# A change to a kernel

A Trainium2 kernel in Tile. Each change is traced through the code before it is run; then its result is given, and at the end why.

## The inputs

From the reference program:

~~~python
kernel_name = 'mk_conv_preact_d4_conv_nchw192_6d5073'
~~~

The reference program's inputs, by name, type and shape:

~~~text
x: float32 [2, 192, 96, 96]
L0_conv_w_reduce: float32 [180, 192]
L0_conv_b_reduce: float32 [180]
L0_conv_w_offset: float32 [360, 180]
L0_conv_b_offset: float32 [360]
L0_conv_w_dcnw: float32 [180, 180, 3, 3]
L0_conv_b_dcnw: float32 [180]
L0_conv_w_dcnh: float32 [180, 180, 3, 3]
L0_conv_b_dcnh: float32 [180]
L0_conv_w_expand: float32 [192, 180]
L0_conv_b_expand: float32 [192]
L0_conv_w_attn: float32 [2, 180]
L0_conv_b_attn: float32 [2]
L1_conv_merge_w: float32 [192, 192, 1, 1]
L1_conv_merge_b: float32 [192]
L2_conv_Wk: float32 [192, 192]
L2_conv_Wv: float32 [192, 192]
L2_conv_Wr: float32 [192, 192]
L2_conv_Wo: float32 [192, 192]
L2_conv_ln_g: float32 [192]
L2_conv_ln_b: float32 [192]
L2_conv_w_decay: float32 [192]
L2_conv_u: float32 [192]
L3_conv_W_in: float32 [768, 192]
L3_conv_conv_w: float32 [384, 1, 4]
L3_conv_conv_b: float32 [384]
L3_conv_W_x: float32 [44, 384]
L3_conv_W_dt: float32 [384, 12]
L3_conv_b_dt: float32 [384]
L3_conv_A_log: float32 [384, 16]
L3_conv_D: float32 [384]
L3_conv_W_out: float32 [192, 384]
~~~

## The kernel

This version passes the check below. Parts that the changes do not touch are left out, as marked.

~~~python
from contextlib import ExitStack
import concourse.bass as bass
from concourse import mybir
from concourse.masks import make_identity
F32 = mybir.dt.float32
I32 = mybir.dt.int32
AF = mybir.ActivationFunctionType
ALU = mybir.AluOpType
AX = mybir.AxisListType
PSUM = bass.MemoryType.PSUM
DRAM = bass.MemoryType.DRAM
B, C, H, W = 2, 192, 96, 96
HW = H * W
P = 128
CH = 96
CM, MH = 180, 90
G, CG, KK = 10, 18, 9
NS = 2 * G * KK
# ... lines 19 to 36 left out
FEW = 4
N512 = HW // 512
KCH = -(-G * KK * CG // P)
EPS = 1e-5
# ... lines 41 to 46 left out
class Net:
    def __init__(self, tc, ctx, ins):
        self.tc, self.nc, self.ins = tc, tc.nc, ins
        nc = self.nc
        self.const = ctx.enter_context(tc.tile_pool(name="const", bufs=1))
        self.dram = ctx.enter_context(tc.tile_pool(name="dram", bufs=1, space=DRAM))
        self.ident = self.const.tile([P, P], F32, name="ident")
        make_identity(nc, self.ident)
        self.eps = self.const.tile([P, 1], F32, name="eps")
        nc.vector.memset(self.eps, EPS)
# ... lines 57 to 65 left out
    def gn(self, layer, b, stats):
# ... lines 67 to 69 left out
        with tc.tile_pool(name=f"gn{layer}{b}", bufs=1) as sm, tc.tile_pool(
            name=f"gnp{layer}{b}", bufs=1, space=PSUM
        ) as ps:
# ... lines 73 to 75 left out
            pm = ps.tile([CH, 2], F32, name="pm")
            nc.tensor.matmul(pm, self.gmat, mv[:, :, 0], start=True, stop=True)
            mean = sm.tile([CH, 2], F32, name="mean")
            nc.vector.tensor_copy(mean, pm)
# ... lines 80 to 83 left out
            pv = ps.tile([CH, 2], F32, name="pv")
            nc.tensor.matmul(pv, self.gmat, d, start=True, stop=True)
            sd = sm.tile([CH, 2], F32, name="sd")
            nc.scalar.activation(sd, pv, AF.Sqrt, bias=self.eps[:CH])
# ... lines 88 to 95 left out
    def stats_of(self, src, b, stats):
        nc, tc = self.nc, self.tc
        with tc.tile_pool(name=f"st{b}", bufs=4 - 2 * b) as sb:
# ... lines 99 to 107 left out
    def layer0(self, x, out):
        nc, tc, ins = self.nc, self.tc, self.ins
        new = [self.new_stats(1, b) for b in range(B)]
        with ExitStack() as ctx:
            wp = ctx.enter_context(tc.tile_pool(name="w0", bufs=1))
# ... lines 113 to 120 left out
            far = wp.tile([1, B], I32, name="far")
            sums = [self.dram.tile([2, CM], F32, name=f"sums_d{b}") for b in range(B)]
            with tc.tile_pool(name="wn0", bufs=1) as wn:
# ... lines 124 to 127 left out
                wall, bias = self.reduce_constants(wn, xp_d, o_d)
                with tc.tile_pool(name="r0", bufs=4) as sb, tc.tile_pool(
                    name="r0p", bufs=6, space=PSUM
                ) as ps:
# ... lines 132 to 134 left out
                    for i, _ in enumerate(
                        self.reduce0(
                            x[0], gns[0], wall, bias, xp_d[0], o_d[0], sb, ps, "pr", nc.scalar
# ... lines 138 to 144 left out
                with tc.tile_pool(name="r1", bufs=2) as sb:
                    aside = (x[1], gns[1], wall, bias, xp_d[1], o_d[1], sb)
                    self.near0(0, xp_d[0], o_d[0], u_d[0], f_d[0], sums[0], far, top[0], con, aside)
                self.near0(1, xp_d[1], o_d[1], u_d[1], f_d[1], sums[1], far, top[1], con)
            for b in range(B):
                rv = nc.values_load(far[0:1, b : b + 1], min_val=0, max_val=1)
                with tc.If(rv > 0):
                    self.far0(b, xp_d[b], o_d[b], f_d[b], sums[b])
            we = ctx.enter_context(tc.tile_pool(name="we0", bufs=1))
            wex = self.load(
                "w_exp", [MH, 2, C], ins["w_exp"].rearrange("(k p) o -> p k o", k=2), we
# ... lines 156 to 161 left out
            for b in range(B):
                few = (top[b], at_d, u_d[b], xp_d[b])
                self.expand0(b, x, out, f_d[b], sums[b], few, wex, bex, wat, bat, new[b])
        return new
    def reduce_constants(self, wn, xp_d, o_d):
        nc, tc, ins = self.nc, self.tc, self.ins
        wall = wn.tile([CH, 2, CM + 2 * NS], F32, name="wall")
        bias = wn.tile([P, CM + 2 * NS], F32, name="bias")
        with tc.tile_pool(name="wr0", bufs=1) as wr, tc.tile_pool(
            name="wrp0", bufs=2, space=PSUM
        ) as ps:
# ... lines 173 to 180 left out
            nc.vector.tensor_copy(
                bias[:, :CM].rearrange("p (e q c) -> p e q c", e=2, c=CG),
# ... lines 183 to 199 left out
            for k in range(2):
                back = wr.tile([MH, 2, CH], F32, name="back")
                for m in range(2):
                    pt = ps.tile([P, 2 * NS], F32, name="pt")
# ... lines 204 to 206 left out
                    nc.vector.tensor_copy(back[:, m], pt[:MH, :CH])
                pt = ps.tile([P, 2 * NS], F32, name="pt")
                for m in range(2):
                    nc.tensor.matmul(pt[:CH], back[:, m], woff[:, m], start=m == 0, stop=m == 1)
# ... lines 211 to 213 left out
            pt = ps.tile([P, 2 * NS], F32, name="pt")
            for m in range(2):
                nc.tensor.matmul(pt, many[:, m], woff[:, m], start=m == 0, stop=m == 1)
            nc.vector.tensor_copy(bias[:, CM:], pt)
# ... lines 218 to 241 left out
        return wall, bias
    def reduce0(self, x, gn, wall, bias, xp_d, o_d, sb, ps, name, queue):
# ... lines 244 to 250 left out
        for p0 in range(0, HW, P):
# ... lines 252 to 260 left out
            for i in range(2):
                pr = ps.tile([P, 512], F32, name=name)
                for k in range(2):
                    nc.tensor.matmul(
                        pr[:, :cut],
# ... lines 266 to 270 left out
                prs.append(pr)
            yield
            pr = prs[0]
            nc.vector.tensor_tensor(xk[:, :CM], pr[:, :CM], bias[:, :CM], ALU.add)
            nc.vector.tensor_tensor(
                xk[:, CW : CW + cut - CM], pr[:, CM:cut], bias[:, CM:cut], ALU.add
            )
            nc.vector.tensor_tensor(
                xk[:, CW + cut - CM :], prs[1][:, :cut], bias[:, cut:], ALU.add
# ... lines 280 to 297 left out
        at = (first + (a - 1) * W - 1) * 2 * NS + 3 * a * c
# ... lines 299 to 303 left out
    def near_constants(self, wn, at_d):
# ... lines 305 to 307 left out
        with tc.tile_pool(name="pl0", bufs=1) as tmp:
# ... lines 309 to 319 left out
            def count(out, v, step, n):
                nc.vector.memset(out, 0.0)
                for i in range(1, n):
                    nc.vector.tensor_scalar(ge, v, float(step * i), None, ALU.is_ge)
                    nc.vector.tensor_tensor(out, out, ge, ALU.add)
            raw = self.load("b_off", [P, 2 * NS], rows_of(ins["b_off"], P), tmp)
            at = tmp.tile([P, len(TILES), 4], F32, name="at")
            inner = tmp.tile([P, 2], F32, name="inner")
            whole = tmp.tile([P, 1], F32, name="whole")
            for kind, (rows, columns) in enumerate(TILES):
                row, column = at[:, kind, 0:1], at[:, kind, 2:3]
                count(row, lane, columns, rows)
                nc.vector.scalar_tensor_tensor(
                    column, row, float(-columns), lane, ALU.mult, ALU.add
                )
                for a, (v, n) in enumerate(((row, rows), (column, columns))):
                    first = at[:, kind, 2 * a + 1 : 2 * a + 2]
                    count(whole, v, PS, n // PS)
                    nc.vector.tensor_scalar(
                        first, whole, float(PS), float(-REACH), ALU.mult, ALU.add
# ... lines 340 to 358 left out
            nc.vector.memset(corner[:, 0, nt : nt + 3], float(W - 1))
            ramp(corner[:, 1, nt : nt + 3], [[32, 3]], -1)
            ramp(corner[:, 0, nt + 3 :], [[32, 4]], -1)
            nc.vector.memset(corner[:, 1, nt + 3 :], float(W - 1))
# ... lines 363 to 374 left out
        for w in range(WS):
            nc.vector.memset(step[:, w : w + 1], float(w))
# ... lines 377 to 407 left out
        for cv in range(2):
            for c in range(0, CM, CO):
                for half in range(2):
                    lo, hi = max(c, half * MH), min(c + CO, half * MH + MH)
                    if lo < hi:
                        nc.gpsimd.dma_start(
                            out=bo[cv * CO + lo - c : cv * CO + hi - c, c // CO : c // CO + 1],
                            in_=ins["b_dcn"][lo - half * MH : hi - half * MH, cv, half : half + 1],
# ... lines 416 to 418 left out
    def near0(self, b, xp_d, o_d, u_d, f_d, sums, far, top, con, aside=None):
        nc, tc = self.nc, self.tc
        with ExitStack() as ctx:
            sb = ctx.enter_context(tc.tile_pool(name=f"n0{b}", bufs=2))
            s1 = ctx.enter_context(tc.tile_pool(name=f"n0s{b}", bufs=1))
            ss = ctx.enter_context(tc.tile_pool(name=f"n0t{b}", bufs=3))
            s4 = ctx.enter_context(tc.tile_pool(name=f"n0u{b}", bufs=3))
            sv = ctx.enter_context(tc.tile_pool(name=f"n0v{b}", bufs=3))
            sh = ctx.enter_context(tc.tile_pool(name=f"n0h{b}", bufs=3))
            pst = ctx.enter_context(tc.tile_pool(name=f"n0q{b}", bufs=5, space=PSUM))
            psf = ctx.enter_context(tc.tile_pool(name=f"n0f{b}", bufs=1, space=PSUM))
            tot = s1.tile([P, NO, STRIPS + 1], F32, name="tot")
            lst = s1.tile([P, NT, 8], F32, name="lst")
            origin = FRAME - REACH
            def positions(kind, tile, y0, x0):
# ... lines 434 to 458 left out
                away = s1.tile([P, 2, NS], F32, name="away")
                nc.scalar.activation(away, u, AF.Abs, bias=con["mid"])
                yield
                out = s1.tile([P, NS], F32, name="out")
# ... lines 463 to 468 left out
            def hats(u, l, ng):
# ... lines 470 to 481 left out
                nc.scalar.activation(hs, hs, AF.Relu, bias=con["ones"], scale=-1.0)
# ... lines 483 to 505 left out
            def turn(sp):
# ... lines 507 to 510 left out
                    pt = pst.tile([P, 512], F32, name="pt").rearrange("p (s w) -> p s w", w=LT)
# ... lines 512 to 526 left out
            def sample(sts, xw, l, kind, parts, patches):
# ... lines 528 to 538 left out
                for i in range(min(4, len(patches))):
                    j = i % together
                    if j == 0:
                        pvs = [pst.tile([P, 512], F32, name="pt") for e in range(2)]
                    for h in range(nh):
                        win, r0, c0, nr, ncol, _, _ = patches[4 * h + i]
                        w = n * nr * ncol
                        for q in range(2):
# ... lines 547 to 549 left out
                            for e in range(2):
                                nc.tensor.matmul(
# ... lines 552 to 555 left out
                                    )[:, s0 : s0 + n, r0 : r0 + nr, c0 : c0 + ncol],
# ... lines 557 to 624 left out
            def done(i, fa, ed):
                first = 8 * i - 2
                lo, hi = max(first, 0), min(first + 8, H)
                r0, n = lo - first, hi - lo
                nc.vector.tensor_tensor(
                    fa[:, :, r0 : r0 + n, W:],
                    fa[:, :, r0 : r0 + n, W:],
# ... lines 632 to 634 left out
                rows = fa[:, :, r0 : r0 + n, 2 : 2 + W]
# ... lines 636 to 651 left out
            fa = s1.tile([P, 3, 10, W + 4], F32, name="fa")
            nc.gpsimd.memset(fa, 0.0)
            ed = s1.tile([P, 3, H + 4, 4], F32, name="ed")
# ... lines 655 to 694 left out
            ctx.enter_context(
# ... lines 696 to 729 left out
            sts = {0: [turn(sps[0]), turn(sps[1])]}
# ... lines 731 to 745 left out
            for k, (n, l) in enumerate(stages):
# ... lines 747 to 761 left out
                if k + 1 < len(stages):
                    sts[k + 1] = [turn(sps[turned])]
# ... lines 764 to 767 left out
                if l == 0:
# ... lines 769 to 771 left out
                    half = parts[1] * parts[2]
                    main, more = (
                        v[:, : parts[0] * m * half].rearrange("p (h s n) -> p h s n", s=m, n=half)
# ... lines 775 to 784 left out
                if two:
                    sts[k + 1].append(turn(sps[turned]))
# ... lines 787 to 797 left out
            total = s1.tile([P, NO], F32, name="total")
            nc.vector.tensor_reduce(total, tot, AX.X, ALU.add)
            nc.vector.scalar_tensor_tensor(
                total, con["bo"], float(HW), total, ALU.mult, ALU.add
            )
            for c in range(NO):
                for cv in range(2):
                    m = min(CO, CM - c * CO)
                    nc.sync.dma_start(
                        out=sums[cv, c * CO : c * CO + m].unsqueeze(1),
                        in_=total[cv * CO : cv * CO + m, c : c + 1],
                    )
            more = s1.tile([P, 2], F32, name="more")
# ... lines 811 to 824 left out
            m1 = s1.tile([P, 1], F32, name="m1")
            nc.vector.tensor_reduce(m1, more, AX.X, ALU.max)
            pm = pst.tile([P, 512], F32, name="pt")
            nc.tensor.transpose(pm[0:1, :P], m1, self.ident)
            m2 = s1.tile([1, 1], F32, name="m2")
            nc.vector.tensor_reduce(m2, pm[0:1, :P], AX.X, ALU.max)
            nc.vector.tensor_scalar(m2, m2, 0.0, None, ALU.is_gt)
            nc.vector.tensor_copy(far[:, b : b + 1], m2)
            pm = pst.tile([P, 512], F32, name="pt")
            nc.tensor.matmul(pm[:, 0:1], con["one"], m2, start=True, stop=True)
            none = s1.tile([P, 1], F32, name="none")
            nc.vector.tensor_scalar(none, pm[:, 0:1], -1.0, 1.0, ALU.mult, ALU.add)
            nc.vector.tensor_scalar(top, top, none, None, ALU.mult)
    def far0(self, b, xp_d, o_d, f_d, sums_d):
        nc, tc, ins = self.nc, self.tc, self.ins
        S = G * KK
        with ExitStack() as ctx:
            wp = ctx.enter_context(tc.tile_pool(name=f"w0f{b}", bufs=1))
            sb = ctx.enter_context(tc.tile_pool(name=f"d0{b}", bufs=1))
            pst = ctx.enter_context(tc.tile_pool(name=f"d0t{b}", bufs=2, space=PSUM))
            psf = ctx.enter_context(tc.tile_pool(name=f"d0f{b}", bufs=2, space=PSUM))
# ... lines 846 to 862 left out
            sums = wp.tile([MH, 2, 2], F32, name="sums")
            nc.vector.memset(sums, 0.0)
# ... lines 865 to 883 left out
            with tc.For_i(0, HW // P, 1) as ti:
# ... lines 885 to 910 left out
                nc.vector.tensor_scalar(pos, pos, 0.0, float(W + 1), ALU.max, ALU.min)
# ... lines 912 to 933 left out
                nc.vector.scalar_tensor_tensor(
                    row, lo[:, 0], float(QW), lo[:, 1], ALU.mult, ALU.add
                )
                idx = sb.tile([P, NS], I32, name="idx")
                nc.vector.scalar_tensor_tensor(idx, row, float(G), groups, ALU.mult, ALU.add)
                for cv in range(2):
# ... lines 940 to 962 left out
                        pt = pst.tile([P, 4, P], F32, name="pt")
# ... lines 964 to 982 left out
                    for m in range(2):
                        nc.scalar.activation(
                            f[:, m], pf[:, m], AF.Identity, bias=bd[:, cv, m : m + 1]
# ... lines 986 to 988 left out
                    nc.vector.tensor_tensor(
                        sums[:, :, cv : cv + 1], sums[:, :, cv : cv + 1], part, ALU.add
# ... lines 991 to 995 left out
            for cv in range(2):
                nc.sync.dma_start(
                    out=sums_d[cv].rearrange("(k p) -> p k", k=2), in_=sums[:, :, cv]
                )
    def missed0(self, b, few, sm, sb):
# ... lines 1001 to 1017 left out
        def plus(x, by, y):
            out = new(x.shape[2:])
            nc.vector.scalar_tensor_tensor(out, x, float(by), y, ALU.mult, ALU.add)
# ... lines 1021 to 1041 left out
        key = top[:, :FEW]
        on = scalar(key, 0.0, ALU.is_gt)
        tile_, s = split(key, 256)
# ... lines 1045 to 1054 left out
        nc.vector.tensor_scalar(row, tile_, float(LT), lane, ALU.mult, ALU.add)
# ... lines 1056 to 1064 left out
        ipos = [whole(first), whole(scalar(first, float(NS), ALU.add))]
# ... lines 1066 to 1077 left out
        spot, weight, inside, at = None, [], [], []
        for i in range(2):
            c = scalar(low, float(i), ALU.add)
# ... lines 1081 to 1090 left out
        on = both(on, both(valid[:, :, 0], valid[:, :, 1], ALU.mult), ALU.mult)
        spot = plus(out[:, :, 0], W, out[:, :, 1])
        share = new((4,))
        got = sm.tile([P, FEW, 4, CW], F32, name="got")
        for k in range(4):
# ... lines 1096 to 1104 left out
            index = whole(
                scalar(
                    plus(at[i][:, :, 0], PITCH, at[j][:, :, 1]),
                    float(FRAME * PITCH + FRAME),
# ... lines 1109 to 1118 left out
        turn = sm.tile([P, G], F32, name="turn")
        nc.gpsimd.iota(
            turn,
# ... lines 1122 to 1127 left out
        nc.vector.tensor_tensor(
            mask,
            turn.unsqueeze(1).to_broadcast([P, FEW, G]),
# ... lines 1131 to 1154 left out
    def expand0(self, b, x, out, f_d, sums, few, wex, bex, wat, bat, new):
        nc, tc = self.nc, self.tc
        T = 512
        with tc.tile_pool(name=f"e0{b}", bufs=3) as sb, tc.tile_pool(
            name=f"e0s{b}", bufs=1
        ) as sm, tc.tile_pool(name=f"e0p{b}", bufs=4, space=PSUM) as ps, tc.tile_pool(
            name=f"e0q{b}", bufs=1, space=PSUM
        ) as pa:
# ... lines 1163 to 1165 left out
            for cv in range(2):
                nc.sync.dma_start(
                    out=total[:, :, cv], in_=sums[cv].rearrange("(k p) -> p k", k=2)
# ... lines 1169 to 1197 left out
            nc.scalar.activation(lg, lg, AF.Exp)
            nc.vector.tensor_tensor(top, lg[:, 0:1], lg[:, 1:2], ALU.add)
            nc.vector.reciprocal(top, top)
            at = sm.tile([P, 2], F32, name="at")
# ... lines 1202 to 1205 left out
            extra = sm.tile([P, FEW, C], F32, name="extra")
            for r in range(FEW):
# ... lines 1208 to 1215 left out
                for k in range(2):
                    nc.tensor.matmul(pd[:, :C], dt[:, k], wex[:, k], start=k == 0, stop=k == 1)
                nc.vector.tensor_scalar(
                    extra[:, r], pd[:, :C], share[:, r : r + 1], None, ALU.mult
                )
            line = sm.tile([P, T], F32, name="line")
# ... lines 1222 to 1228 left out
            for n in range(HW // T):
# ... lines 1230 to 1239 left out
                nc.scalar.activation(mix, ft[:, 1], AF.Copy, scale=at[:MH, 0:1])
# ... lines 1241 to 1248 left out
                nc.vector.tensor_scalar(spot, spot, float(-T), None, ALU.add)
# ... lines 1250 to 1273 left out
    def layer1(self, x, out, stats):
        nc, tc = self.nc, self.tc
        R = 16
        T = R * W
        new = [self.new_stats(2, b) for b in range(B)]
        gns = [self.gn(1, b, stats[b]) for b in range(B)]
        with tc.tile_pool(name="w1", bufs=1) as wp, tc.tile_pool(
            name="l1", bufs=2
        ) as sb, tc.tile_pool(name="l1p", bufs=4, space=PSUM) as ps:
            wm = self.load_halves("w_merge", C, wp)
# ... lines 1284 to 1313 left out
                        )
                        nc.vector.scalar_tensor_tensor(
                            t[:, k], pad[:, k, 1 : R + 1, mid], 5.0, ud, ALU.mult, ALU.subtract
                        )
                        nc.vector.tensor_tensor(t[:, k], t[:, k], lr, ALU.subtract)
                    y = sb.tile([CH, 2, T], F32, name="y")
                    tf = t.rearrange("p k y x -> p k (y x)")
                    xf = xt.rearrange("p k y x -> p k (y x)")
                    for i in range(T // 512):
                        cols = slice(i * 512, (i + 1) * 512)
                        for m in range(2):
                            pe = ps.tile([CH, 512], F32, name="pe")
                            for k in range(2):
                                nc.tensor.matmul(
                                    pe,
                                    wm[:, k, m * CH : (m + 1) * CH],
                                    tf[:, k, cols],
                                    start=k == 0,
                                    stop=k == 1,
                                )
                            nc.vector.scalar_tensor_tensor(
                                y[:, m, cols],
                                pe,
                                bm[:, m : m + 1],
                                xf[:, m, W + i * 512 : W + (i + 1) * 512],
                                ALU.add,
                                ALU.add,
                            )
                            nc.vector.bn_stats(
                                new[b][:, m, r // R * (T // 512) + i, :], y[:, m, cols]
                            )
                    nc.scalar.dma_start(
                        out=halves(out[b])[:, :, r * W : r * W + T], in_=y
                    )
        return new
    def layer2(self, x, out, stats):
        nc, tc, ins = self.nc, self.tc, self.ins
        T = 512
        NC = HW // T
        HP = P // 2
        FAR = 60.0
        new = [self.new_stats(3, b) for b in range(B)]
        gns = [self.gn(2, b, stats[b]) for b in range(B)]
        with ExitStack() as ctx:
            wp = ctx.enter_context(tc.tile_pool(name="w2", bufs=1))
            sb = ctx.enter_context(tc.tile_pool(name="l2", bufs=2))
# ... lines 1360 to 1369 stand in the diff
                src = ins[name]
                nc.sync.dma_start(out=t[:CH, 0:1], in_=src[:, 0:1])
                nc.sync.dma_start(out=t[CH:, 0:1], in_=src[: P - CH, 1:2])
                for e in range(2):
                    nc.sync.dma_start(out=t[e * HP : (e + 1) * HP, 1:2], in_=src[P - CH :, 1:2])
                return t
            u, ew, ln_g, ln_b = (packed(n) for n in ("u", "w_decay", "ln_g", "ln_b"))
            nc.scalar.activation(ew, ew, AF.Exp)
            w = wp.tile([P, 2], F32, name="w")
            nc.vector.tensor_scalar(w, ew, -1.0, None, ALU.mult)
            nu = wp.tile([P, 2], F32, name="nu")
            nc.vector.tensor_scalar(nu, u, -1.0, None, ALU.mult)
            less = wp.tile([P, P], F32, name="less")
            nc.vector.memset(less, -1.0 / C)
            center = wp.tile([P, P], F32, name="center")
            nc.vector.tensor_tensor(center, self.ident, less, ALU.add)
            mean = wp.tile([P, 3, 2], F32, name="mean")
            nc.vector.memset(mean, 0.0)
            turn = wp.tile([2, 3, P], F32, name="turn")
            for g in range(2):
                nc.vector.memset(mean[:, g, g : g + 1], 1.0 / C)
                nc.vector.memset(mean[g * HP : (g + 1) * HP, 2, g : g + 1], 1.0 / C)
            for g in range(3):
                pt = pm.tile([P, T], F32, name="pm")
                nc.tensor.transpose(pt[:2, :P], mean[:, g], self.ident)
                nc.vector.tensor_scalar(turn[:, g], pt[:2, :P], -0.5 * C, None, ALU.mult)
            def parts(g):
                if g < 2:
                    return [(slice(0, P), g)]
                return [(slice(e * HP, (e + 1) * HP), e) for e in range(2)]
            def centered(put, h):
                for g in range(3):
                    pt = pm.tile([P, T], F32, name="pm")
                    n = h(g)[0].shape[-1]
                    for to, b in parts(g):
                        src = [(slice(0, P), b), (slice(b * HP, (b + 1) * HP), 2)]
                        for i, (at, k) in enumerate(src):
                            same = k == g
                            nc.tensor.matmul(
                                pt[to, :n],
                                (center if same else less)[at, to],
                                h(k)[0][at],
                                start=i == 0,
                                stop=i == 1,
                                tile_position=(at.start, to.start),
                            )
                    put(g, pt[:, :n])
            raw = wp.tile([P, 2, C], F32, name="raw")
            nc.sync.dma_start(out=raw[:, 0], in_=ins["w_o"][:P])
            for e in range(2):
                nc.sync.dma_start(out=raw[e * HP : (e + 1) * HP, 1], in_=ins["w_o"][P:])
            bo = wp.tile([CH, 2], F32, name="bo")
            for m in range(2):
                pt = pm.tile([P, T], F32, name="pm")
                cols = slice(m * CH, (m + 1) * CH)
                nc.tensor.matmul(pt[:CH, 0:1], raw[:, 0, cols], ln_b[:, 0:1], start=True, stop=False)
                nc.tensor.matmul(
                    pt[:CH, 0:1], raw[:HP, 1, cols], ln_b[:HP, 1:2], start=False, stop=True
                )
                nc.vector.tensor_copy(bo[:, m : m + 1], pt[:CH, 0:1])
            for k in range(2):
                nc.vector.tensor_scalar(raw[:, k], raw[:, k], ln_g[:, k : k + 1], None, ALU.mult)
            wo = wp.tile([P, 2, C], F32, name="wo")
            def weights(g, pt):
                if g != 1:
                    nc.vector.tensor_copy(wo[:, g // 2], pt)
            centered(weights, lambda g: (raw[:, g // 2],))
            half_d = self.dram.tile([3, NC, P, 3, T], F32, name="half_d")
            weights_of = {}
            for n in "kvr":
                for b in range(B):
                    t = wp.tile([CH, 2, C], F32, name=f"w{n}{b}")
                    for k in range(2):
                        nc.vector.tensor_scalar(
                            t[:, k], plain[n][:, k], gns[b][0][:, k : k + 1], None, ALU.mult
                        )
                    weights_of[n, b] = t
            def project(pe, g, weight, rhs):
                for to, b in parts(g):
                    cols = slice(0, P) if g < 2 else slice(P, C)
# ... lines 1450 to 1458 left out
            bias = {}
            for n in "vr":
                bias[n] = wp.tile([P, 3], F32, name=f"bias{n}")
                for g in range(3):
                    pt = pm.tile([P, T], F32, name="pm")
# ... lines 1464 to 1469 left out
                    if n == "v":
                        nc.vector.tensor_copy(bias[n][:, g : g + 1], pt[:, 0:1])
                    else:
                        nc.vector.tensor_scalar(
                            bias[n][:, g : g + 1], pt[:, 0:1], FAR, None, ALU.add
                        )
            far = wp.tile([P, 1], F32, name="far")
            nc.vector.memset(far, FAR)
            ctx.enter_context(
                tc.manual_schedule(
                    engines={
                        mybir.EngineType.PE,
                        mybir.EngineType.Activation,
                        mybir.EngineType.DVE,
                        mybir.EngineType.Pool,
                    }
                )
            )
            tc.keep_in_program_order(
                nc.scalar.preload_act_table_set("natural_log_exp_and_others")
            )
            seq = [(False, c, g) for c in range(NC) for g in range(3)]
            seq += [(True, c, g) for c in reversed(range(NC)) for g in range(3)]
            got = [{} for _ in seq]
            xts = {}
            chunks = {}
            last = {}
            def load(i):
                back, c, g = seq[i]
                if g == 0:
                    xts[back, c] = []
                    for b in range(B):
                        xt = sb.tile([CH, 2, T], F32, name=f"xt{b}")
                        nc.sync.dma_start(out=xt, in_=halves(x[b])[:, :, c * T : (c + 1) * T])
                        xts[back, c].append(xt)
            def load_half(i):
                back, c, g = seq[i]
                if back:
                    t = s4.tile([P, 3, T], F32, name="hv")
                    nc.sync.dma_start(out=t, in_=half_d[g, c])
                    got[i]["half"] = t
                    got[i]["v"] = t[:, 2]
            def key(i):
                back, c, g = seq[i]
                k = pk.tile([P, T], F32, name="k")
                project(k, g, lambda b: weights_of["k", b], lambda b, j: xts[back, c][b][:, j])
                got[i]["k"] = k
            def value(i):
                back, c, g = seq[i]
                pe = pv.tile([P, T], F32, name="v")
                project(pe, g, lambda b: weights_of["v", b], lambda b, j: xts[back, c][b][:, j])
                hv = s4.tile([P, 3, T], F32, name="hv")
                nc.scalar.activation(hv[:, 2], pe, AF.Identity, bias=bias["v"][:, g : g + 1])
                got[i].update(hv=hv, v=hv[:, 2])
            def gate(i):
# ... lines 1525 to 1534 stand in the diff
                return (slice(1, T + 1), slice(0, T)) if seq[i][0] else (slice(0, T), slice(1, T + 1))
            def carry(i):
                back, c, g = seq[i]
                opq = sb.tile([P, 3, T + 1], F32, name=f"opq{g}")
                first, end = (T, 0) if back else (0, T)
                if (back, g) in last:
                    nc.scalar.copy(opq[:, :, first], last[back, g][:, :, end])
                else:
                    nc.gpsimd.memset(opq[:, 0, first : first + 1], -1e38)
                    nc.gpsimd.memset(opq[:, 1:, first], 0.0)
                last[back, g] = opq
                got[i].update(opq=opq, first=first)
            def top(i):
                g = seq[i][2] // 2
                was, now = spans(i)
                opq, first, k = (got[i][n] for n in ("opq", "first", "k"))
                nc.vector.tensor_tensor_scan(
                    along(i, opq[:, 0, now]),
                    w[:, g : g + 1].to_broadcast([P, T]),
                    along(i, k),
                    opq[:, 0, first : first + 1],
                    ALU.add,
                    ALU.max,
                )
                z = sb.tile([P, T], F32, name="z")
                nc.vector.tensor_tensor(z, k, opq[:, 0, was], ALU.subtract)
                got[i]["z"] = z
            def weight(i, name, pool, tile, scale, bias):
                g = seq[i][2] // 2
                t = sb.tile([P, T], F32, name="t")
                nc.scalar.activation(t, got[i]["z"], AF.Relu, bias=bias[:, g : g + 1], scale=scale)
                e = pool.tile([P, T], F32, name=tile)
                nc.scalar.activation(e, t, AF.Exp, scale=-1.0)
                got[i][name] = e
            def weighted(i):
                if seq[i][0]:
                    weight(i, "b", sb, "b2", -1.0, w)
                    weight(i, "a", pa, "e", 1.0, ew)
                else:
                    weight(i, "b", sb, "b2", -1.0, w)
                    weight(i, "a", pm, "pm", 1.0, ew)
                weight(i, "eb", sb, "eb", -1.0, nu)
                weight(i, "ea", pa, "e", 1.0, u)
            def times_v(i):
                bv = sb.tile([P, T], F32, name="bv")
                nc.gpsimd.tensor_tensor(bv, got[i]["b"], got[i]["v"], ALU.mult)
                got[i]["bv"] = bv
            def sums(i):
                was, now = spans(i)
                opq, first, a = (got[i][n] for n in ("opq", "first", "a"))
                for j, add in ((2, got[i]["b"]), (1, got[i]["bv"])):
                    nc.vector.tensor_tensor_scan(
                        along(i, opq[:, j, now]),
                        along(i, a),
                        along(i, add),
                        opq[:, j, first : first + 1],
                        ALU.mult,
                        ALU.add,
                    )
                if seq[i][0]:
                    nd = s3.tile([P, 2, T], F32, name="nd")
                else:
                    nd = got[i]["hv"]
                got[i]["nd"] = nd
                for j, s in ((1, 2), (0, 1)):
                    nc.vector.tensor_tensor(nd[:, j], got[i]["ea"], opq[:, s, was], ALU.mult)
            def own(i):
                eb, v = got[i]["eb"], got[i]["v"]
                ev = sb.tile([P, T], F32, name="ev")
                nc.gpsimd.tensor_tensor(ev, eb, v, ALU.mult)
                got[i]["ev"] = ev
            def ended(i):
                nd = got[i]["nd"]
                nc.gpsimd.tensor_tensor(nd[:, 1], nd[:, 1], got[i]["eb"], ALU.add)
                nc.gpsimd.tensor_tensor(nd[:, 0], nd[:, 0], got[i]["ev"], ALU.add)
                back, c, g = seq[i]
                if not back:
                    nc.sync.dma_start(out=half_d[g, c], in_=nd)
# ... lines 1613 to 1638 stand in the diff
                nc.vector.scalar_tensor_tensor(
                    chunks[c][:, g], nd[:, 0], -0.5, r0, ALU.mult, ALU.mult
                )
            def tail(c):
                h = chunks[c]
                yos = []
                for b in range(B):
                    yo = s1.tile([CH, 2, T], F32, name=f"yo{b}")
                    nc.sync.dma_start(out=yo, in_=halves(x[b])[:, :, c * T : (c + 1) * T])
                    yos.append(yo)
                yield
                sq = s1.tile([P, 3, T], F32, name="sq")
                centered(
                    lambda g, pt: nc.scalar.activation(sq[:, g], pt, AF.Square),
                    lambda g: (h[:, g],),
                )
                yield
                yield
                pt = pm.tile([P, T], F32, name="pm")
                for g in range(3):
                    nc.tensor.matmul(pt[:2], mean[:, g], sq[:, g], start=g == 0, stop=g == 2)
                r0 = s1.tile([2, T], F32, name="rs0")
                nc.scalar.activation(r0, pt[:2], AF.Ln, bias=self.eps[:2])
                nc.scalar.activation(r0, r0, AF.Exp, scale=-0.5)
# ... lines 1663 to 1672 stand in the diff
                    nc.tensor.matmul(pt, turn[:, g], rs, start=True, stop=True)
                    nc.vector.tensor_tensor(h[:, g], h[:, g], pt, ALU.mult)
                yield
                for m in range(2):
                    yield
                    cols = slice(m * CH, (m + 1) * CH)
                    pts = [pm.tile([P, T], F32, name="pm") for _ in range(B)]
                    for b in range(B):
                        nc.tensor.matmul(pts[b][:CH], wo[:, 0, cols], h[:, b], start=True, stop=False)
                    for b in range(B):
                        at = slice(b * HP, (b + 1) * HP)
                        nc.tensor.matmul(
                            pts[b][:CH],
                            wo[at, 1, cols],
                            h[at, 2],
                            start=False,
                            stop=True,
                            tile_position=(at.start, 0),
                        )
                    for b in range(B):
                        yo = yos[b]
                        nc.vector.scalar_tensor_tensor(
                            yo[:, m],
                            pts[b][:CH],
                            bo[:, m : m + 1],
                            yo[:, m],
                            ALU.add,
                            ALU.add,
                        )
                        nc.vector.bn_stats(new[b][:, m, c, :], yo[:, m])
                        if m == 1:
                            nc.sync.dma_start(
                                out=halves(out[b])[:, :, c * T : (c + 1) * T], in_=yo
                            )
                    yield
            n = len(seq)
            def at(f, i):
                if 0 <= i < n:
                    f(i)
            def back(i):
# ... lines 1713 to 1741 stand in the diff
                if back(i + 1):
# ... lines 1743 to 1755 stand in the diff
                    tails = tails[-1:] + [tail(seq[i - 2][1])]
            for t in tails:
                for _ in t:
                    pass
        return new
    def layer3(self, x, out, stats):
        nc, tc, ins = self.nc, self.tc, self.ins
        T = 512
        NC = HW // T
        NBC = 2 * NST
        NV = 4
        NQ = ND * NV
        gns = [self.gn(3, b, stats[b]) for b in range(B)]
        with ExitStack() as ctx:
            wp = ctx.enter_context(tc.tile_pool(name="w3", bufs=1))
            s1 = ctx.enter_context(tc.tile_pool(name="l3s", bufs=1))
            sb = ctx.enter_context(tc.tile_pool(name="l3", bufs=2))
            s3 = ctx.enter_context(tc.tile_pool(name="l3h", bufs=3))
            sc = ctx.enter_context(tc.tile_pool(name="l3c", bufs=4))
            dr = ctx.enter_context(tc.tile_pool(name="l3d", bufs=2, space=DRAM))
            w_in = self.load_halves("w_in", 2 * DI, wp)
            cw = self.load("conv_w", [P, ND, 4], pool=wp)
            cb = self.load("conv_b", [P, ND], pool=wp)
            wx = wp.tile([P, ND, NBC + DTR], F32, name="wx")
            src = ins["w_x"].rearrange("(d p) o -> p d o", p=P)
            nc.sync.dma_start(out=wx[:, :, :NST], in_=src[:, :, DTR + NST :])
            nc.sync.dma_start(out=wx[:, :, NST:NBC], in_=src[:, :, DTR : DTR + NST])
            nc.sync.dma_start(out=wx[:, :, NBC:], in_=src[:, :, :DTR])
            wdt = wp.tile([NBC + DTR, DI], F32, name="wdt")
            nc.vector.memset(wdt, 0.0)
            nc.sync.dma_start(out=wdt[NBC:], in_=ins["w_dt"])
            pick = wp.tile([NST, NST, 8], F32, name="pick")
            nc.vector.tensor_copy(
                pick, self.ident[:NST, :NST].unsqueeze(2).to_broadcast([NST, NST, 8])
            )
            b2 = self.load("b_dt", [P, ND], pool=wp)
            nc.vector.tensor_tensor(b2, b2, b2, ALU.add)
            alog = self.load("A_log", [P, ND, NST], pool=wp)
            dsk = self.load("D", [P, ND], pool=wp)
            w_out = self.load("w_out", [P, ND, C], ins["w_out"].rearrange("(d p) o -> p d o", p=P), wp)
            same = wp.tile([P, 32], F32, name="same")
            nc.vector.tensor_reduce(
                same, self.ident.rearrange("p (r m) -> p m r", r=4), axis=AX.X, op=ALU.add
            )
            spread = wp.tile([P, NV, NST, 8], F32, name="spread")
            for v in range(NV):
# ... lines 1802 to 1819 left out
            with tc.tile_pool(name="l3z", bufs=1, space=PSUM) as pz:
# ... lines 1821 to 1843 left out
            nc.scalar.activation(nA, nA, AF.Exp)
            nc.vector.tensor_scalar(nA, nA, -1.0, None, ALU.mult)
            ps = ctx.enter_context(tc.tile_pool(name="l3p", bufs=1, space=PSUM))
            pa = ctx.enter_context(tc.tile_pool(name="l3a", bufs=5, space=PSUM))
# ... lines 1848 to 1857 left out
            ctx.enter_context(
# ... lines 1859 to 1872 left out
            def early(s):
# ... lines 1874 to 1876 left out
                xn = s1.tile([CH, 2, T], F32, name="xn")
                gs, gb = gns[b]
                for k in range(2):
                    nc.scalar.activation(
                        xn[:, k], xt[:, k], AF.Identity, bias=gb[:, k : k + 1], scale=gs[:, k : k + 1]
# ... lines 1882 to 1884 left out
                xi = s1.tile([P, ND, T + 3], F32, name="xi")
# ... lines 1886 to 1909 left out
                for d in range(ND):
# ... lines 1911 to 1916 left out
                    nc.scalar.activation(us[:, d], pe, AF.Identity, bias=cb[:, d : d + 1])
# ... lines 1918 to 1921 left out
            def late(s):
# ... lines 1923 to 1943 left out
                du = s1.tile([P, ND, T], F32, name="du")
                ud = dr.tile([ND, NV, 8, 4, T], F32, name="ud")
                got[s].update(xd=xd, cs=rows[0], bs=rows[1], dl=dl, ud=ud)
                ln = s1.tile([P, ND, T], F32, name="ln")
                yield
                for d in range(ND):
# ... lines 1950 to 1954 left out
                    nc.scalar.activation(du[:, d], pe, AF.Abs, bias=b2[:, d : d + 1])
                    nc.scalar.activation(dl[:, d], pe, AF.Relu, bias=b2[:, d : d + 1])
                    yield
                nc.scalar.activation(du, du, AF.Exp, scale=-1.0)
                nc.scalar.activation(ln, du, AF.Identity, bias=1.0)
                yield
                nc.vector.scalar_tensor_tensor(du, ln, -1.0, du, ALU.add, ALU.subtract)
                nc.scalar.activation(ln, ln, AF.Ln)
# ... lines 1963 to 2004 left out
            def decay(k):
                s, q, _, _ = where(k)
                for r in range(4):
                    da = got[s]["da", q][r]
                    nc.scalar.activation(
                        da, da, AF.Exp, scale=nA[:, 4 * q + r : 4 * q + r + 1]
# ... lines 2011 to 2067 left out
            def gate(k):
                s, q, i, v = where(k)
                if i == 0:
                    got[s]["y"] = s1.tile([P, ND, T], F32, name="y")
# ... lines 2072 to 2074 left out
            def output(s):
                b, c = steps[s]
                y = got[s]["y"]
                xr = s1.tile([CH, 2, T], F32, name="xr")
# ... lines 2079 to 2172 left out
def network(tc, ins, out):
    with ExitStack() as ctx:
        net = Net(tc, ctx, ins)
        x = ins["x"]
        xs = [net.dram.tile([B, C, HW], F32, name=f"x{i}_d") for i in range(1, 4)]
# ... lines 2178 to 2181 left out
def arrays_of(inputs):
    import numpy as np
    a = {k: np.asarray(v) for k, v in inputs.items()}
    l0, l1, l2, l3 = ({k[8:]: v for k, v in a.items() if k.startswith(f"L{i}_conv_")} for i in range(4))
# ... lines 2186 to 2190 left out
    got = {
        "x": a["x"].reshape(B, C, HW),
# ... lines 2193 to 2233 left out
def kernel(**inputs):
# ... lines 2235 to 2244 left out
    out = nc.dram_tensor("out_0", (B, C, HW), mybir.dt.from_np(np.dtype("float32")), kind="ExternalOutput").ap()
# ... lines 2246 to 2248 left out
    return r.results[0]["out_0"].reshape(B, C, H, W)
~~~

## The check

Each version is built for the chip and then run in the instruction-level simulator with its race detector on. The run must end, and the outputs must be finite and agree with the reference within bounds. A version can fail by a data race, a semaphore race, a deadlock, NaN or inf, wrong values, a read of memory that it has not written, or a refusal by the build. The simulator fills memory that was never written with NaN and refuses most reads of bytes that still belong to an earlier tile. Tile gives a tile its slot at its first write; tiles of one tag take their slots in the order in which the code first writes them, while other ready work may be reordered; a deadlock over slots is found when the kernel is built. The race detector takes semaphore waits and drains, with what follows from them, as order. Queue order serves between TensorE's matmuls and transposes, except in the row-tile case below; on another engine it does not order a compute instruction's write after an earlier compute instruction's read, whatever the distance. It also counts as data races, when nothing orders them, two engines on one PSUM bank and 32-partition quadrant, reads included; two matmuls from different row tiles of one tiling mode into one bank and quadrant; and two Pool instructions in which different Q7 cores both read or both write the same 16 partitions, the cores being counted from each operand's start partition. A wait on an engine's compute instruction covers its earlier compute instructions. Most reads of SBUF or PSUM bytes last written under another tensor's name are refused, padding included.

## Change 1, to the kernel above

~~~diff
--- before.py
+++ after.py
@@ -1360,10 +1360,11 @@
             s3 = ctx.enter_context(tc.tile_pool(name="l2s", bufs=3))
             s4 = ctx.enter_context(tc.tile_pool(name="l2t", bufs=4))
             s1 = ctx.enter_context(tc.tile_pool(name="l2o", bufs=1))
-            pk = ctx.enter_context(tc.tile_pool(name="l2k", bufs=2, space=PSUM))
-            pv = ctx.enter_context(tc.tile_pool(name="l2v", bufs=1, space=PSUM))
+            pk = ctx.enter_context(tc.tile_pool(name="l2k", bufs=1, space=PSUM))
+            pv = ctx.enter_context(tc.tile_pool(name="l2v", bufs=2, space=PSUM))
             pa = ctx.enter_context(tc.tile_pool(name="l2a", bufs=2, space=PSUM))
-            pm = ctx.enter_context(tc.tile_pool(name="l2m", bufs=3, space=PSUM))
+            pr = ctx.enter_context(tc.tile_pool(name="l2r", bufs=1, space=PSUM))
+            pm = ctx.enter_context(tc.tile_pool(name="l2m", bufs=2, space=PSUM))
             plain = {n: self.load_halves(f"w_{n}", C, wp) for n in "kvr"}
             def packed(name):
                 t = wp.tile([P, 2], F32, name=f"p_{name}")
@@ -1525,10 +1526,9 @@
                 back, c, g = seq[i]
                 pe = pv.tile([P, T], F32, name="v")
                 project(pe, g, lambda b: weights_of["r", b], lambda b, j: xts[back, c][b][:, j])
-                er = sb.tile([P, T], F32, name="er")
-                nc.scalar.activation(er, pe, AF.Relu, bias=bias["r"][:, g : g + 1])
-                nc.scalar.activation(er, er, AF.Exp, bias=far, scale=-1.0)
-                got[i]["er"] = er
+                nc.scalar.activation(pe, pe, AF.Relu, bias=bias["r"][:, g : g + 1])
+                nc.scalar.activation(pe, pe, AF.Exp, bias=far, scale=-1.0)
+                got[i]["er"] = pe
             def along(i, ap):
                 return ap[:, ::-1] if seq[i][0] else ap
             def spans(i):
@@ -1613,26 +1613,24 @@
             def crossed(i):
                 nd, half = got[i]["nd"], got[i]["half"]
                 nc.gpsimd.tensor_tensor(half[:, 0], half[:, 0], nd[:, 1], ALU.mult)
+                nc.gpsimd.tensor_tensor(nd[:, 1], nd[:, 1], half[:, 1], ALU.mult)
             def joined(i):
                 nd, half = got[i]["nd"], got[i]["half"]
-                nc.vector.tensor_tensor(nd[:, 0], nd[:, 0], half[:, 1], ALU.mult)
-                nc.vector.tensor_tensor(nd[:, 1], nd[:, 1], half[:, 1], ALU.mult)
                 nc.vector.scalar_tensor_tensor(
                     nd[:, 1], got[i]["er"], 1.0, nd[:, 1], ALU.add, ALU.mult
                 )
+                nc.vector.tensor_tensor(nd[:, 0], nd[:, 0], half[:, 1], ALU.mult)
                 nc.gpsimd.tensor_tensor(nd[:, 0], nd[:, 0], half[:, 0], ALU.add)
-                r0 = sb.tile([P, T], F32, name="r0")
+                r0 = pr.tile([P, T], F32, name="r0")
                 nc.scalar.activation(r0, nd[:, 1], AF.Ln)
                 nc.scalar.activation(r0, r0, AF.Exp, scale=-1.0)
                 got[i]["r0"] = r0
-            def inverse(i):
-                nd = got[i]["nd"]
-                nc.gpsimd.tensor_tensor(nd[:, 1], nd[:, 1], got[i]["r0"], ALU.mult)
             def scaled(i):
                 back, c, g = seq[i]
                 nd, r0 = got[i]["nd"], got[i]["r0"]
                 if g == 0:
                     chunks[c] = s3.tile([P, 3, T], F32, name="h")
+                nc.vector.tensor_tensor(nd[:, 1], nd[:, 1], r0, ALU.mult)
                 nc.vector.scalar_tensor_tensor(
                     r0, nd[:, 1], -2.0, r0, ALU.add, ALU.mult
                 )
@@ -1663,10 +1661,10 @@
                 yield
                 yield
                 rs = s1.tile([2, T], F32, name="rs")
-                nc.vector.scalar_tensor_tensor(rs, pt[:2], EPS, r0, ALU.add, ALU.mult)
-                nc.gpsimd.tensor_tensor(rs, rs, r0, ALU.mult)
+                nc.vector.scalar_tensor_tensor(pt[:2], pt[:2], EPS, r0, ALU.add, ALU.mult)
+                nc.vector.tensor_tensor(pt[:2], pt[:2], r0, ALU.mult)
+                nc.vector.scalar_tensor_tensor(rs, pt[:2], -3.0, r0, ALU.add, ALU.mult)
                 yield
-                nc.vector.scalar_tensor_tensor(rs, rs, -3.0, r0, ALU.add, ALU.mult)
                 yield
                 for g in range(3):
                     pt = pm.tile([P, T], F32, name="pm")
@@ -1713,29 +1711,27 @@
                 return 0 <= i < n and seq[i][0]
             for i in range(6):
                 at(load, i)
-            for i in range(3):
-                key(i)
             for i in range(2):
                 carry(i)
+                key(i)
                 value(i)
                 top(i)
+            key(2)
+            carry(2)
             weighted(0)
             times_v(0)
             tails = []
             for i in range(n + 9):
                 at(load, i + 6)
                 at(load_half, i + 2)
-                at(key, i + 3)
-                at(carry, i + 2)
                 for t in tails:
                     next(t, None)
                 if back(i - 1):
                     crossed(i - 1)
-                if back(i - 2):
-                    inverse(i - 2)
                 if i < n:
                     own(i)
                 at(weighted, i + 1)
+                at(carry, i + 3)
                 at(times_v, i + 1)
                 if i + 2 < n and not back(i + 2):
                     value(i + 2)
@@ -1743,13 +1739,14 @@
                     gate(i + 1)
                 if i < n:
                     sums(i)
+                if back(i - 2):
+                    scaled(i - 2)
                 at(top, i + 2)
+                at(key, i + 3)
                 if i < n:
                     ended(i)
                 if back(i - 1):
                     joined(i - 1)
-                if back(i - 2):
-                    scaled(i - 2)
                 for t in tails:
                     next(t, None)
                 if back(i - 2) and seq[i - 2][2] == 2:
~~~

### Trace

1. The diff, in order.
 - Pools: `pk` 2→1, `pv` 1→2, new `pr` 1, `pm` 3→2, `pa` stays 2.
 - `gate`: `er` becomes the `pv` tile, with Relu and Exp done in place in PSUM.
 - `crossed` gains a Pool multiply of `nd[:, 1]` by `half[:, 1]`. `joined` loses that multiply on DVE and puts `r0` in `pr`. `inverse` goes, and `scaled` does its multiply on DVE.
 - `tail`: the products of `pt[:2]` are formed in place in PSUM, and `rs` is written once, one yield earlier.
 - Prologue and loop: `carry(i + 3)` now follows `weighted(i + 1)`, `key(i + 3)` follows `top(i + 2)`, and `scaled(i - 2)` follows `sums(i)`.

2. Does PSUM still fit? A `[P, 512]` F32 tile is 2048 bytes, one bank. Before: 2+1+2+3 = 8. After: 1+2+2+1+2 = 8, the bank count the Trainium skill's PSUM page gives. It fits.

3. Operand rules. `scalar_tensor_tensor(nd[:, 1], er, 1.0, nd[:, 1])` has one PSUM tensor input. In `scaled`, `nd` is SBUF and `r0` PSUM. In `tail`, `pt` is PSUM and `r0` is an `s1` tile. Outputs are F32. Pool's multiplies in `crossed` use `half` and `nd`, from `s4` and `s3`, which are SBUF, and the Pool instructions that read `r0` are removed. All are legal.

4. Arithmetic of the backward join. `crossed` forms half0·nd1 before it alters nd1, then nd1·half1. `joined` multiplies by (er+1) and then forms nd0·half1 + half0. The products are the same as before.

5. `pk` with one slot. Prologue: `key(0)`, `top(0)`, `key(1)`, `top(1)`, `key(2)`. In trip i, `top(i + 2)` reads k(i+2), then `key(i + 3)` writes. Both readers of k are in `top`, so the slot is free by then.

6. `pv` with two slots, backward. `gate(i + 1)` comes in trip i, while er(i) and er(i−1) are still held; er(i−1) is last read by `joined(i - 1)` later in trip i. Does that close a cycle? PE holds at the gate until DVE reaches `joined(i - 1)`. Ahead of it DVE has `sums(i)`, `scaled(i - 2)`, `top(i + 2)` and `ended(i)`'s inputs. k(i+2) was made in trip i−1, and the weights and r0(i−2) come from ACT work issued before this gate. Nothing there needs the held matmul, so this costs a stall and no cycle.

7. `pr` with one slot. r0(i−2) is last read in `scaled(i - 2)`, now ahead of `joined(i - 1)`, which writes the next one. Closed by that order.

8. `carry(i + 3)`. Trip 0 runs `own(0)`, `weighted(1)`, `carry(3)`, `times_v(1)`, `value(2)`, `sums(0)`. seq[3] is (False, 1, 0), so `(back, g) in last` holds and the copy `nc.scalar.copy(opq[:, :, first], last[back, g][:, :, end])` reads opq(0)[:, 0:3, 512]. Row 0 was written by `top(0)`. Who has written rows 1 and 2 at column 512? Only `sums(0)` writes there, through `opq[:, j, now]`, and it stands later. The memsets of `carry(0)` touch column 0 alone. In the old order `carry(i + 2)` read opq(i−1), whose sums ran one trip earlier. So ACT reads bytes of this tile that nothing has written, on any schedule that keeps the traced order. This is a fault at run time.

9. `pm` with two slots, in `tail`. Yields, counted by `next` calls:
 - next 1 loads `yo`; next 2 makes `sq`; next 3 is empty.
 - next 4 writes `pt` and does the Ln/Exp of `r0`; next 5 is empty; next 6 reads `pt` on DVE and makes `rs`.
 - next 7 is empty; next 8 runs the three `turn` matmuls; next 9 is empty.
 - next 10 takes `pts` for m=0; next 11 is empty; next 12 takes `pts` for m=1.

10. How far apart are two tails? A tail is born every third backward trip, and each trip calls `next` twice, so the distance is 6. `tails = tails[-1:] + [tail(...)]` puts the older first. So the older's next 10 runs with the younger's next 4, and the older's next 12 with the younger's next 6, the older going first in each round.

11. Slots from there. In round 10/4 the older takes both slots for m=0 and DVE frees them; then the younger's `pt` takes one. In round 11/5 no `pm` tile is made. In round 12/6 the older wants two tiles while `pt` holds one of the two slots: pts[0] gets the free one, and pts[1] must wait for the younger's `pt`.

12. Can `pt` be released? Its last readers are the younger's next 6 instructions on DVE, ending with `nc.vector.scalar_tensor_tensor(rs, pt[:2], -3.0, r0, ...)`. Ahead of them on DVE stand the older's next 12 instructions that read `pts[b][:CH]`. Those for b=1 need pts[1]'s matmuls. Even pts[0] is completed by a matmul issued after pts[1]'s first one on PE. `manual_schedule` names both PE and DVE, and PE's first matmul into pts[1] waits for `pt`. The ring is closed: PE waits on the release of `pt`, whose DVE readers wait behind DVE work that needs PE.

13. Could other order break the ring? It could if DVE ran the younger's reads first, but the order of that engine is the code's. With three slots `pt` plus two `pts` fitted exactly, which agrees with the passing code. The `weight` use of `"pm"` is forward only and does not relieve it. The ring recurs wherever two tails overlap, first when the second tail reaches its next 6.

14. Weighing. Two faults are certain: the read in step 8, met when the program runs, and the ring over `pm` slots in steps 11 and 12, met while the build assigns slots. The build comes first, so the forecast is a deadlock over the `pm` slots. If the build let it through, the unwritten `opq` rows would be next.

Verdict before the run: it deadlocks (chance of passing: 3 in 100).

### Result

The version deadlocked.

~~~text
DeadlockException: Deadlock detected!
Tile yo0_86267 (needed by I-86268, InstDMACopy from kernel.py::1645) is waiting for a slot of tag 'yo0' (without tag= or offset=, a tile's tag is its name) of pool 'l2o' (bufs=1); all of that tag's slots are held by yo0_86069.
Tile yo1_86269 (needed by I-86270, InstDMACopy from kernel.py::1645) is waiting for a slot of tag 'yo1' (without tag= or offset=, a tile's tag is its name) of pool 'l2o' (bufs=1); all of that tag's slots are held by yo1_86071.
Tile xt0_85801 (needed by I-85802, InstDMACopy from kernel.py::1504) is waiting for a slot of tag 'xt0' (without tag= or offset=, a tile's tag is its name) of pool 'l2' (bufs=2); all of that tag's slots are held by xt0_85543, xt0_85671.
Tile xt1_85803 (needed by I-85804, InstDMACopy from kernel.py::1504) is waiting for a slot of tag 'xt1' (without tag= or offset=, a tile's tag is its name) of pool 'l2' (bufs=2); all of that tag's slots are held by xt1_85545, xt1_85673.
Tile k_85842 (needed by I-85843, InstMatmult from kernel.py::1452) is waiting for a slot of tag 'k' (without tag= or offset=, a tile's tag is its name) of pool 'l2k' (bufs=1); all of that tag's slots are held by k_85793.
Tile e_85815 (needed by I-85816, InstActivation from kernel.py::1567) is waiting for a slot of tag 'e' (without tag= or offset=, a tile's tag is its name) of pool 'l2a' (bufs=2); all of that tag's slots are held by e_85766, e_85774.
Tile hv_85899 (needed by I-85900, InstDMACopy from kernel.py::1510) is waiting for a slot of tag 'hv' (without tag= or offset=, a tile's tag is its name) of pool 'l2t' (bufs=4); all of that tag's slots are held by hv_85718, hv_85756, hv_85805, hv_85847.
If the tiles on a line above must be live at the same time, raise bufs= for their tag or give some of them another tag.
  line 2243, in kernel: with tile.TileContext(nc) as tc:
~~~

## Trying a fix

Step 8 names the line, `carry(i + 3)` ahead of `sums(i)`, but the build already rings there. Counting numbers back from k_85842, `key(57)` of trip 54, makes e_85766 and e_85774 the `a` and `ea` of item 54, and e_85815 the `a` of item 55. ACT waits in `weighted(55)` for `sums(54)`. The scans of `sums(54)` write column `end` of opq(54), which the copy of `carry(57)`, earlier in the code, reads; they wait for that copy, and it stands behind `weighted(55)` on ACT. The other printed waits follow or are ordinary. The repair must put the copy behind `sums(i)`, where its values exist and still before `top(i + 3)`. Steps 11 and 12 find a second ring over `pm`, hidden here: the younger tail's `pt` must be read one call earlier, in its empty next 5.

~~~diff
--- before.py
+++ after.py
@@ -1660,9 +1660,9 @@
                 nc.scalar.activation(r0, r0, AF.Exp, scale=-0.5)
                 yield
-                yield
                 rs = s1.tile([2, T], F32, name="rs")
                 nc.vector.scalar_tensor_tensor(pt[:2], pt[:2], EPS, r0, ALU.add, ALU.mult)
                 nc.vector.tensor_tensor(pt[:2], pt[:2], r0, ALU.mult)
                 nc.vector.scalar_tensor_tensor(rs, pt[:2], -3.0, r0, ALU.add, ALU.mult)
+                yield
                 yield
                 yield
@@ -1732,5 +1732,4 @@
                     own(i)
                 at(weighted, i + 1)
-                at(carry, i + 3)
                 at(times_v, i + 1)
                 if i + 2 < n and not back(i + 2):
@@ -1740,4 +1739,5 @@
                 if i < n:
                     sums(i)
+                at(carry, i + 3)
                 if back(i - 2):
                     scaled(i - 2)
~~~

`sums(i)` no longer waits for a later ACT copy, and the copy reads written columns. Two `opq` slots per group hold items i and i+3. The younger `pt` is read in round 11/5, so both `pm` slots are free for the older tail's next 12; the yield count stays the same. PSUM stays at 8 banks. The new DVE reads need only ACT work from the previous trip. An unseen ring around the single `k` or the two `pv` slots is the remaining risk. Chance of passing: 87 in 100.

The patched version passed the check.

The run confirms that the two moves together pass; it was not run on a chip. It does not prove the `pm` hunk, which no run tested alone. One correction: "need only ACT work" leaves out the PE matmuls that write `pt`, also of the previous trip. One limit: the count back from k_85842 crosses the left-out body of `project`. The patch cures the fault; it gives up the copy ahead of `sums(i)` and one call's delay of `rs`.

## Why change 1 failed

The rule that decides comes from the code and the message: a slot waits for its last tile's readers, and a write waits for a read that stands earlier in the code. On engines kept in program order the two can close a ring. Before the change, `at(carry, i + 2)` copied item i−1, already summed, so the scans of item i waited for no later ACT copy. Forward, `a` goes to `pm`, so one `e` tile per item left slack in `pa`.

On a chip. The build stops while the instructions are being ordered, so no program exists and nothing reaches a chip.

The trace in hindsight. The verdict was right, but for a wrong cause. Step 14's forecast of "a deadlock over the `pm` slots" did not come: the message lists no `pm` tile.

Step 8 found the deciding line, and its unwritten read is there, but "This is a fault at run time" is only half of it. The same order already closes a ring in the build, once backward items take two `e` tiles each. No step counted the live tiles of `pa`.

The `pm` ring of steps 11 and 12 holds on a recount, though no run showed it. The patched version has neither the unwritten read nor that ring, since `pt` is read before the older tail takes its last pair.

To carry over. When a copy is moved ahead of the instructions that write its source, check both what it now reads and which in-order engine now has to reach it first: count the slots that the engine's preceding work needs and who releases them.
